# A change to a kernel

A Trainium2 kernel in Tile for eight cores. Each change is traced through the code before it is run; then its result is given, and at the end why.

## The inputs

From the reference program:

~~~python
kernel_name = 'mk_seq_postln_d1_jaxref_r4_66ff6c'
~~~

The reference program's inputs, by name, type and shape, before any split over the cores:

~~~text
L0_attn_hidden_states: bfloat16 [1, 2048, 512]
L0_attn_w_qa: bfloat16 [384, 512]
L0_attn_q_a_ln_w: bfloat16 [384]
L0_attn_w_qb: bfloat16 [3072, 384]
L0_attn_w_kva: bfloat16 [192, 512]
L0_attn_kv_a_ln_w: bfloat16 [128]
L0_attn_w_kvb: bfloat16 [4096, 128]
L0_attn_w_o: bfloat16 [512, 2048]
L0_ffn_weight: bfloat16 [512, 512]
L0_ffn_scale_weight: bfloat16 [512]
L0_ffn_bias: bfloat16 [512]
~~~

## The kernel

This version passes the check below.

~~~python
import numpy as np
import concourse.bass as bass
from concourse import mybir
F32 = mybir.dt.float32
BF16 = mybir.dt.bfloat16
ACT = mybir.ActivationFunctionType
ALU = mybir.AluOpType
AX = mybir.AxisListType
GROUPS = [list(range(8))]
def input_shard_spec():
    return {}
def _tables():
    import ml_dtypes
    inv_freq = 1.0 / 10000.0 ** (np.arange(0, 64, 2, dtype=np.float32) / 64)
    t = np.arange(2048, dtype=np.float32)
    fr = np.outer(t, inv_freq.astype(np.float32)).astype(np.float32)
    cos, sin = np.cos(fr), np.sin(fr)
    ktab = np.concatenate([cos, sin], axis=1).reshape(8, 2, 128, 64).transpose(0, 2, 1, 3).reshape(8, 128, 128)
    qtab = np.zeros((8, 2, 128, 256), np.float32)
    for i in range(8):
        rows = np.arange(256) * 8 + i
        c, s = cos[rows].T, sin[rows].T
        qtab[i] = np.concatenate([c, c, c, c], axis=0), np.concatenate([s, s, s, s], axis=0)
    k = np.arange(128)[:, None]
    j = np.arange(16)[None, :]
    mask = np.stack([(k <= 8 * j + i) for i in range(8)]).astype(np.float32)
    cmn = np.eye(128).astype(ml_dtypes.bfloat16)
    rank = np.broadcast_to(np.arange(8, dtype=np.float32)[:, None, None], (8, 128, 16))
    percore = np.concatenate([ktab, mask, rank, qtab[:, 0], qtab[:, 1]], axis=2).astype(ml_dtypes.bfloat16)
    return cmn, percore
def kernel(tc, ins, outs):
    nc = tc.nc
    cmn_np, percore_np = _tables()
    cmn_d = nc.inline_tensor(cmn_np, name="cmntab")
    percore_d = nc.inline_tensor(percore_np, name="coretab")
    x = ins["L0_attn_hidden_states"]
    w_qa, w_qb = ins["L0_attn_w_qa"], ins["L0_attn_w_qb"]
    w_kva, w_kvb, w_o = ins["L0_attn_w_kva"], ins["L0_attn_w_kvb"], ins["L0_attn_w_o"]
    q_ln, kv_ln = ins["L0_attn_q_a_ln_w"], ins["L0_attn_kv_a_ln_w"]
    f_w, f_s, f_b = ins["L0_ffn_weight"], ins["L0_ffn_scale_weight"], ins["L0_ffn_bias"]
    out = outs[0]
    FULL = 2048
    LMIN, LMAX = 2.0 ** -60, 2.0 ** 60
    SCALE = 192.0 ** -0.5
    with (
        tc.tile_pool(name="cst", bufs=1) as cst,
        tc.tile_pool(name="wrk", bufs=2) as wrk,
        tc.tile_pool(name="wr1", bufs=1) as wr1,
        tc.tile_pool(name="pp", bufs=3) as pp,
        tc.psum_pool(name="psS", bufs=4) as psS,
        tc.psum_pool(name="psO", bufs=2) as psO,
        tc.psum_pool(name="psM", bufs=1) as psM,
    ):
        xkv = cst.tile([128, 2, 512], BF16, name="xkv")
        wkva = cst.tile([128, 2, 512], BF16, name="wkva")
        cmn = cst.tile([128, 128], BF16, name="cmn")
        ident = cmn[:]
        xq = cst.tile([128, 2, 512], BF16, name="xq")
        wqa = cst.tile([128, 3, 512], BF16, name="wqa")
        ctab = cst.tile([128, 672], BF16, name="ctab")
        kt = ctab[:, 0:128].rearrange("p (b d) -> p b d", b=2)
        mk, rank_col, qcos, qsin = ctab[:, 128:144], ctab[:, 144:145], ctab[:, 160:416], ctab[:, 416:672]
        kvln = cst.tile([128, 128], BF16, name="kvln")
        qln = cst.tile([128, 3], BF16, name="qln")
        wqbn = cst.tile([128, 16, 384], BF16, name="wqbn")
        wqbp = cst.tile([128, 8, 384], BF16, name="wqbp")
        wkb = cst.tile([128, 16, 128], BF16, name="wkb")
        wvl = cst.tile([128, 2, 128], BF16, name="wvl")
        wol = cst.tile([128, 4, 256], BF16, name="wol")
        fw = cst.tile([128, 4, 512], BF16, name="fw")
        fs = cst.tile([128, 4], BF16, name="fs")
        fb = cst.tile([1, 512], BF16, name="fb")
        eps6 = cst.tile([128, 1], F32, name="eps6")
        eps5 = cst.tile([128, 1], F32, name="eps5")
        ones = cst.tile([128, 128], BF16, name="ones")
        warm = cst.tile([128, 512], BF16, name="warm")
        nc.scalar.preload_act_table_set("natural_log_exp_and_others")
        nc.vector.memset(ones[:], 1.0)
        nc.vector.memset(warm[:], 0.0)
        nc.vector.memset(eps6[:], 1e-6)
        nc.vector.memset(eps5[:], 1e-5)
        nc.sync.dma_start(out=wkva[:, 0, :], in_=w_kva[0:128, :])
        nc.sync.dma_start(out=wkva[0:64, 1, :], in_=w_kva[128:192, :])
        nc.gpsimd.dma_start(out=cmn[:], in_=cmn_d[:, :])
        nc.gpsimd.dma_start(out=kvln[:], in_=kv_ln[:].unsqueeze(0).partition_broadcast(128))
        nc.gpsimd.dma_start(out=qln[:], in_=q_ln[:].rearrange("(j p) -> p j", p=128))
        pid = nc.partition_id()
        xrow = x[0]
        xint = xrow.rearrange("(b p i) d -> i p b d", b=2, p=128, i=8)
        xblk = xrow.rearrange("(i b p) d -> i p b d", i=8, b=2, p=128)
        nc.sync.dma_start(out=xkv[:], in_=xblk[bass.ds(pid, 1)].squeeze(0))
        nc.sync.dma_start(out=wqa[:], in_=w_qa[:, :].rearrange("(j p) d -> p j d", p=128))
        nc.sync.dma_start(out=xq[:], in_=xint[bass.ds(pid, 1)].squeeze(0))
        nc.sync.dma_start(out=ctab[:], in_=percore_d[bass.ds(pid, 1)].squeeze(0))
        wqb3 = w_qb[:, :].rearrange("(h r) q -> r h q", r=192)
        wqbe = w_qb[:, :].rearrange("(p e r) q -> e r p q", e=2, r=192)
        wkvb3 = w_kvb[:, :].rearrange("(h r) q -> r h q", r=256)
        def load_heads(eng, lo, n):
            hs = slice(lo, lo + n)
            ps = slice(lo // 2, (lo + n) // 2)
            eng.dma_start(out=wqbn[:, hs, :], in_=wqb3[0:128, hs, :])
            eng.dma_start(out=wkb[:, hs, :], in_=wkvb3[0:128, hs, :])
            for e in range(2):
                eng.dma_start(out=wqbp[64 * e:64 * e + 64, ps, :], in_=wqbe[e, 128:192, ps, :])
        load_heads(nc.sync, 0, 4)
        load_heads(nc.sync, 4, 4)
        wt = psS.tile([128, 512], F32, name="S")
        for _ in range(9):
            nc.tensor.matmul(wt[:], lhsT=ones[:], rhs=warm[:], start=True, stop=True)
        def transpose_x(src, name):
            dst = cst.tile([128, 4, 256], BF16, name=name)
            for half in range(2):
                ps = psS.tile([128, 2, 256], BF16, name="S")
                for k in range(2):
                    for b in range(2):
                        c = 2 * half + k
                        nc.tensor.transpose(ps[:, k, b * 128:(b + 1) * 128], src[:, b, c * 128:(c + 1) * 128], ident)
                if half:
                    nc.scalar.copy(dst[:, 2:4], ps[:])
                else:
                    nc.vector.tensor_copy(dst[:, 0:2], ps[:])
            return dst
        wkvaT = cst.tile([128, 4, 192], BF16, name="wkvaT")
        ps = psO.tile([128, 4, 192], BF16, name="o")
        for k in range(4):
            nc.tensor.transpose(ps[:, k, 0:128], wkva[:, 0, k * 128:(k + 1) * 128], ident)
            nc.tensor.transpose(ps[:, k, 128:192], wkva[0:64, 1, k * 128:(k + 1) * 128], ident[0:64, 0:64])
        nc.vector.tensor_copy(wkvaT[:], ps[:])
        xkvT = transpose_x(xkv, "xkvT")
        kv = psO.tile([128, 2, 192], F32, name="o")
        for b in range(2):
            for k in range(4):
                nc.tensor.matmul(kv[:, b, :], lhsT=xkvT[:, k, b * 128:(b + 1) * 128], rhs=wkvaT[:, k, :],
                                 start=(k == 0), stop=(k == 3))
        ssk = wrk.tile([128, 2], F32, name="ssk")
        junk = wr1.tile([128, 128], F32, name="junk")
        for b in range(2):
            nc.scalar.activation(junk[:], kv[:, b, 0:128], ACT.Square, accum_out=ssk[:, b:b + 1])
        rk = wrk.tile([128, 2], F32, name="rk")
        nc.scalar.activation(rk[:], ssk[:], ACT.Ln, bias=eps6[:], scale=1.0 / 128)
        nc.scalar.activation(rk[:], rk[:], ACT.Exp, scale=-0.5)
        pay = cst.tile([128, 768], BF16, name="pay")
        payK = pay[:, 0:512].rearrange("p (a b k) -> p a b k", a=2, b=2)
        payV = pay[:, 512:768].rearrange("p (b v) -> p b v", b=2)
        t1 = wr1.tile([128, 2, 2, 32], F32, name="t1")
        t2 = wr1.tile([128, 2, 2, 32], F32, name="t2")
        kp = kv[:, :, 128:192].rearrange("p b (a d) -> p b a d", a=2)
        kh = wr1.tile([128, 2, 4, 32], BF16, name="kh")
        nc.vector.tensor_mul(t1[:], kp, kt[:, :, 0:32].unsqueeze(2).broadcast_to([128, 2, 2, 32]))
        nc.vector.tensor_mul(t2[:], kp, kt[:, :, 32:64].unsqueeze(2).broadcast_to([128, 2, 2, 32]))
        nc.vector.tensor_sub(kh[:, :, 0], t1[:, :, 0], t2[:, :, 1])
        nc.vector.tensor_add(kh[:, :, 1], t1[:, :, 1], t2[:, :, 0])
        nc.vector.tensor_add(kh[:, :, 2], t1[:, :, 1], t2[:, :, 0])
        nc.vector.tensor_sub(kh[:, :, 3], t2[:, :, 1], t1[:, :, 0])
        ps = psM.tile([128, 2, 128], BF16, name="m")
        for b in range(2):
            nc.tensor.transpose(ps[:, b, :], kh[:, b].rearrange("p a d -> p (a d)"), ident)
        nc.vector.tensor_copy(payK[:, 1], ps[:])
        ps = psM.tile([128, 2, 128], BF16, name="y")
        for b in range(2):
            nc.vector.scalar_tensor_tensor(payV[:, b, :], kv[:, b, 0:128], rk[:, b:b + 1], kvln[:], ALU.mult, ALU.mult)
            nc.tensor.transpose(ps[:, b, :], payV[:, b, :], ident)
        nc.vector.tensor_copy(payK[:, 0], ps[:])
        kvall = cst.tile([128, 8, 768], BF16, name="kvall")
        with tc.collective(replica_groups=GROUPS, shared_outs=[kvall[:]], sems=1) as cc:
            (recv,) = cc.sems
            inc = cc.remote_dma_broadcast_einops(kvall[:], pay[:], remote_sem=recv, repeat="R p f -> S p R f")
            with tc.issue_after(cc.last_trigger.ins):
                load_heads(nc.gpsimd, 8, 4)
                load_heads(nc.gpsimd, 12, 4)
                nc.gpsimd.dma_start(
                    out=wvl[:],
                    in_=w_kvb[:, :].rearrange("(i h r) q -> i r h q", i=8, h=2, r=256)[bass.ds(pid, 1)].squeeze(0)[128:256],
                )
                nc.gpsimd.dma_start(
                    out=wol[:],
                    in_=w_o[:, :].rearrange("(t p) (i c) -> i p t c", p=128, i=8)[bass.ds(pid, 1)].squeeze(0),
                )
                nc.gpsimd.dma_start(out=fs[:], in_=f_s[:].rearrange("(t p) -> p t", p=128))
                nc.gpsimd.dma_start(out=fb[:], in_=f_b[:].unsqueeze(0))
                nc.gpsimd.dma_start(out=fw[:], in_=f_w[:, :].rearrange("(t p) d -> p t d", p=128))
            cc.wait_inc(recv, inc, acquire=[kvall[:]])
        wqaT = cst.tile([128, 4, 384], BF16, name="wqaT")
        for j in range(3):
            ps = psS.tile([128, 4, 128], BF16, name="S")
            for k in range(4):
                nc.tensor.transpose(ps[:, k, :], wqa[:, j, k * 128:(k + 1) * 128], ident)
            (nc.vector.tensor_copy if j == 1 else nc.scalar.copy)(wqaT[:, :, j * 128:(j + 1) * 128], ps[:])
        xqT = transpose_x(xq, "xqT")
        sq = wr1.tile([128, 3, 256], BF16, name="sq")
        ssq = psM.tile([128, 256], F32, name="m")
        cqs = []
        for j in range(3):
            cq = psS.tile([128, 256], F32, name="S")
            cqs.append(cq)
            for k in range(4):
                nc.tensor.matmul(cq[:], lhsT=wqaT[:, k, j * 128:(j + 1) * 128], rhs=xqT[:, k, :],
                                 start=(k == 0), stop=(k == 3))
            nc.scalar.activation(sq[:, j], cq[:], ACT.Square)
        for j in range(3):
            nc.tensor.matmul(ssq[:], lhsT=ones[:], rhs=sq[:, j, :], start=(j == 0), stop=(j == 2))
        rq = wr1.tile([128, 256], F32, name="rq")
        nc.scalar.activation(rq[:], ssq[:], ACT.Ln, bias=eps6[:], scale=1.0 / 384)
        nc.scalar.activation(rq[:], rq[:], ACT.Exp, scale=-0.5)
        cqn = cst.tile([128, 3, 256], BF16, name="cqn")
        for j in range(3):
            nc.vector.scalar_tensor_tensor(cqn[:, j, :], cqs[j][:], qln[:, j:j + 1], rq[:], ALU.mult, ALU.mult)
        wc = cst.tile([128, 3, 16, 128], BF16, name="wc")
        wp = cst.tile([128, 3, 8, 128], BF16, name="wp")
        qn = cst.tile([128, 16, 256], BF16, name="qn")
        qp = cst.tile([128, 8, 2, 256], BF16, name="qp")
        qpv = qp[:].rearrange("d p e q -> d (p e) q")
        turn = [0]
        def bank(shape, dt, hot):
            turn[0] += 1
            names = ("m", "y") if not hot else ("m", "S", "y", "S")
            n = names[turn[0] % len(names)]
            return (psS if n == "S" else psM).tile(shape, dt, name=n)
        def proj_wp(g, hot):
            pt = bank([128, 2, 3, 128], BF16, hot)
            for p in range(2):
                for j in range(3):
                    nc.tensor.transpose(pt[:, p, j], wqbp[:, 2 * g + p, j * 128:(j + 1) * 128], ident)
            nc.vector.tensor_copy(wp[:, :, 2 * g:2 * g + 2, :].rearrange("c j p d -> c p j d"), pt[:])
        def proj_wc(h, hot):
            ps = bank([128, 3, 128], F32, hot)
            for j in range(3):
                nc.tensor.matmul(ps[:, j, :], lhsT=wqbn[:, h, j * 128:(j + 1) * 128], rhs=wkb[:, h, :], start=True,
                                 stop=True)
            (nc.vector.tensor_copy if h % 2 else nc.scalar.copy)(wc[:, :, h, :], ps[:])
        def proj_qp(g, hot):
            pe = bank([128, 2, 256], F32, hot)
            for p in range(2):
                for j in range(3):
                    nc.tensor.matmul(pe[:, p], lhsT=wp[:, j, 2 * g + p, :], rhs=cqn[:, j, :], start=(j == 0),
                                     stop=(j == 2))
            qe = wrk.tile([128, 2, 256], BF16, name="qe")
            nc.scalar.copy(qe[:], pe[:])
            for e in range(2):
                for d, tab in ((0, qcos), (1, qsin)):
                    nc.vector.tensor_mul(qp[64 * d:64 * d + 64, 2 * g:2 * g + 2, e, :], qe[64 * e:64 * e + 64],
                                         tab[64 * e:64 * e + 64].unsqueeze(1).broadcast_to([64, 2, 256]))
        def proj_qn(h, hot):
            pq = bank([128, 2, 256], F32, hot)
            for e in range(2):
                for j in range(3):
                    nc.tensor.matmul(pq[:, e, :], lhsT=wc[:, j, h + e, :], rhs=cqn[:, j, :], start=(j == 0),
                                     stop=(j == 2))
            (nc.vector.tensor_copy if (h // 2) % 2 else nc.scalar.copy)(qn[:, h:h + 2, :], pq[:])
        for g in range(2):
            proj_wp(g, True)
            for h in range(4):
                proj_wc(4 * g + h, True)
        for g in range(2):
            proj_qp(g, True)
            proj_qn(4 * g, True)
            proj_qn(4 * g + 2, True)
        woT = wr1.tile([128, 2, 512], BF16, name="Pn")
        wovl = cst.tile([128, 2, 512], BF16, name="wovl")
        wov = cst.tile([128, 16, 512], BF16, name="wov")
        fwT = cst.tile([128, 4, 512], BF16, name="fwT")
        fws = wr1.tile([128, 4, 512], BF16, name="far")
        def wo_t(h):
            ps = bank([128, 512], BF16, False)
            for t in range(4):
                nc.tensor.transpose(ps[:, t * 128:(t + 1) * 128], wol[:, t, h * 128:(h + 1) * 128], ident)
            nc.vector.tensor_copy(woT[:, h, :], ps[:])
        def wov_mm(h):
            ps = bank([128, 512], F32, False)
            nc.tensor.matmul(ps[:], lhsT=wvl[:, h, :], rhs=woT[:, h, :], start=True, stop=True)
            nc.vector.tensor_copy(wovl[:, h, :], ps[:])
        def wov_send():
            with tc.collective(replica_groups=GROUPS, shared_outs=[wov[:]], sems=1) as cc:
                (recv,) = cc.sems
                inc = cc.remote_dma_broadcast_einops(wov[:].rearrange("p (r h) d -> p r (h d)", r=8),
                                                     wovl[:].rearrange("p h d -> p (h d)"), remote_sem=recv,
                                                     repeat="R p f -> S p R f")
                cc.wait_inc(recv, inc, acquire=[wov[:]])
        def ffn_scale(t):
            nc.vector.tensor_scalar_mul(fws[:, t, :], fw[:, t, :], fs[:, t:t + 1])
        def ffn_t(k):
            ps = bank([128, 512], BF16, False)
            for t in range(4):
                nc.tensor.transpose(ps[:, t * 128:(t + 1) * 128], fws[:, t, k * 128:(k + 1) * 128], ident)
            nc.vector.tensor_copy(fwT[:, k, :], ps[:])
        fill = []
        for g in (2, 3):
            fill.append([lambda g=g: proj_wp(g, False)])
            for h in range(0, 4, 2):
                fill.append([lambda h=4 * g + h: proj_wc(h, False), lambda h=4 * g + h + 1: proj_wc(h, False)])
            fill.append([lambda g=g: proj_qp(g, False)])
            fill.append([lambda h=4 * g: proj_qn(h, False)])
            fill.append([lambda h=4 * g + 2: proj_qn(h, False)])
        fill.append([lambda: wo_t(0), lambda: wo_t(1)])
        fill.append([lambda: wov_mm(0), lambda: wov_mm(1), wov_send])
        for t in range(4):
            fill.append([lambda t=t: ffn_scale(t)])
        for t in range(4):
            fill.append([lambda t=t: ffn_t(t)])
        groups = [(1, (0, 1)), (1, (2, 3)), (0, (0, 1)), (0, (2,)), (0, (3,))]
        acc_t, o_t, oT_t, cnt_t, y_t, z_t = {}, {}, {}, {}, {}, {}
        def emit_scores(u):
            pair, quads, kb = u
            n = len(quads)
            q0 = max(0, 16 * (kb - 8 * pair))
            qs = slice(128 * pair + q0, 128 * pair + 128)
            KT = kvall[:, kb // 2, (kb % 2) * 128:(kb % 2) * 128 + 128]
            KP = kvall[:, kb // 2, 256 + (kb % 2) * 128:256 + (kb % 2) * 128 + 128]
            Ss = [psS.tile([128, 4, 128], F32, name="S") for _ in quads]
            for S, qd in zip(Ss, quads):
                nc.tensor.matmul(S[:, :, q0:], lhsT=KT, rhs=qn[:, 4 * qd:4 * qd + 4, qs], start=True, stop=False)
            for S, qd in zip(Ss, quads):
                nc.tensor.matmul(S[:, :, q0:], lhsT=KP, rhs=qpv[:, 4 * qd:4 * qd + 4, qs], start=False, stop=True)
            P = pp.tile([128, n, 4, 128], BF16, name="P%d" % n)
            for i, S in enumerate(Ss):
                nc.scalar.activation(P[:, i, :, q0:], S[:, :, q0:], ACT.Exp, scale=SCALE)
            if kb >= 8 * pair:
                Pd = P[:, :, :, q0:q0 + 16].rearrange("p g h q -> p (g h) q")
                nc.vector.tensor_mul(Pd, Pd, mk.unsqueeze(1).broadcast_to([128, 4 * n, 16]))
            return P
        def emit_pv(u, P):
            pair, quads, kb = u
            n = len(quads)
            q0 = max(0, 16 * (kb - 8 * pair))
            nkb = 8 * pair + 8
            V = kvall[:, kb // 2, 512 + (kb % 2) * 128:512 + (kb % 2) * 128 + 128]
            if kb == 0:
                acc_t[u[:2]] = wrk.tile([128, n, 4, 128], BF16, name="acc%d" % n)
                for qd in quads:
                    o_t[pair, qd] = psO.tile([128, 4, 128], F32, name="o")
            acc = acc_t[u[:2]]
            if kb == 0:
                nc.vector.tensor_copy(acc[:], P[:])
            else:
                nc.vector.tensor_add(acc[:, :, :, q0:], acc[:, :, :, q0:], P[:, :, :, q0:])
            for i, qd in enumerate(quads):
                nc.tensor.matmul(o_t[pair, qd][:, :, q0:], lhsT=V, rhs=P[:, i, :, q0:], start=(kb == 0),
                                 stop=(kb == nkb - 1), skip_group_check=True)
            if kb == nkb - 1:
                for i, qd in enumerate(quads):
                    finish_quad(pair, qd, acc[:, i])
        def o_proj(pair, oT, heads, first=False, last=False, again=False):
            if first:
                y_t[pair] = psM.tile([128, 512], F32, name="m" if again else "y")
                nc.tensor.matmul(y_t[pair][:], lhsT=ident, rhs=xq[:, pair, :], start=True, stop=False)
            for h in heads:
                nc.tensor.matmul(y_t[pair][:], lhsT=oT[:, h, :], rhs=wov[:, h, :], start=False,
                                 stop=(last and h == heads[-1]))
        def finish_quad(pair, qd, acc):
            if qd == 0:
                oT_t[pair] = wrk.tile([128, 16, 128], BF16, name="oT")
                cnt_t[pair] = wrk.tile([1, 4], F32, name="cnt")
            oT = oT_t[pair]
            tail = pair == 0 and qd == 3
            ob = o_t[pair, qd]
            if not tail:
                ob = wrk.tile([128, 4, 128], F32, name="ob")
                (nc.vector.tensor_copy if qd % 2 else nc.scalar.copy)(ob[:], o_t[pair, qd][:])
            lp = psM.tile([128, 4, 128], F32, name="m")
            nc.tensor.matmul(lp[:], lhsT=ones[:], rhs=acc, start=True, stop=True)
            lc = wrk.tile([128, 4, 128], F32, name="lc")
            nc.vector.tensor_scalar(lc[:], lp[:], LMIN, LMAX, ALU.max, ALU.min)
            ri = wrk.tile([128, 4, 128], F32, name="ri")
            nc.scalar.activation(ri[:], lc[:], ACT.Ln)
            nc.scalar.activation(ri[:], ri[:], ACT.Exp, scale=-1.0)
            bad = wr1.tile([1, 4, 128], F32, name="bad")
            nc.vector.scalar_tensor_tensor(bad[:], lp[0:1], 1.0, lc[0:1], ALU.mult, ALU.is_equal,
                                           accum_out=cnt_t[pair][:, qd:qd + 1])
            nc.vector.tensor_mul(oT[:, 4 * qd:4 * qd + 4, :], ob[:], ri[:])
            if pair == 0 and qd:
                o_proj(pair, oT, range(4 * qd - 4 if qd == 1 else 4 * qd, 4 * qd + 4), first=(qd == 1), last=(qd == 3))
            if qd == 3:
                if pair == 1:
                    o_proj(pair, oT, range(16), first=True, last=True)
                rest(pair)
                good_f = wrk.tile([1, 1], F32, name="good_f")
                nc.vector.reduce_sum(out=good_f[:], in_=cnt_t[pair][:], axis=AX.X)
                good = wrk.tile([1, 1], mybir.dt.int32, name="good")
                nc.vector.tensor_copy(good[:], good_f[:])
                z_t[pair] = z_t[pair], good
        def exact_attention(pair, oT):
            nk = 1024 * (pair + 1)
            far = wr1.tile([128, 1024], F32, name="far")
            nc.gpsimd.iota(far[:], pattern=[[1, 1024]], base=0, channel_multiplier=-8,
                           allow_small_or_imprecise_dtypes=True)
            rank_f = wrk.tile([128, 1], F32, name="rank_f")
            nc.vector.tensor_copy(rank_f[:], rank_col)
            nc.vector.tensor_scalar(far[:], far[:], rank_f[:], -3.0e38, ALU.is_gt, ALU.mult)
            for h in range(16):
                qs = slice(128 * pair, 128 * pair + 128)
                Sx = wr1.tile([128, 2048], F32, name="Sx")
                for c in range(2 * pair + 2):
                    S = psS.tile([128, 512], F32, name="S")
                    r = 2 * c
                    nc.tensor.matmul(S[:], lhsT=qn[:, h, qs], rhs=kvall[:, r:r + 2, 0:256], start=True, stop=False)
                    nc.tensor.matmul(S[:], lhsT=qpv[:, h, qs], rhs=kvall[:, r:r + 2, 256:512], start=False, stop=True)
                    dst = Sx[:, 512 * c:512 * c + 512]
                    if c >= 2 * pair:
                        nc.vector.tensor_add(dst, S[:], far[:, 512 * (c - 2 * pair):512 * (c - 2 * pair) + 512])
                    else:
                        nc.vector.tensor_copy(dst, S[:])
                m = wrk.tile([128, 1], F32, name="mx")
                nc.vector.reduce_max(out=m[:], in_=Sx[:, 0:nk], axis=AX.X)
                nc.vector.tensor_scalar_sub(Sx[:, 0:nk], Sx[:, 0:nk], m[:])
                l = wrk.tile([128, 1], F32, name="lx")
                nc.scalar.activation(Sx[:, 0:nk], Sx[:, 0:nk], ACT.Exp, scale=SCALE, accum_out=l[:])
                nc.vector.reciprocal(l[:], l[:])
                Pn = wr1.tile([128, 2048], BF16, name="Pn")
                nc.vector.tensor_scalar_mul(Pn[:, 0:nk], Sx[:, 0:nk], l[:])
                o = psO.tile([128, 4, 128], F32, name="o")
                for c in range(nk // 512):
                    tp = psM.tile([128, 4, 128], BF16, name="m")
                    for b in range(4):
                        nc.tensor.transpose(tp[:, b, :], Pn[:, 512 * c + 128 * b:512 * c + 128 * b + 128], ident)
                    PT = wrk.tile([128, 4, 128], BF16, name="PT")
                    nc.vector.tensor_copy(PT[:], tp[:])
                    for b in range(4):
                        kb = 4 * c + b
                        nc.tensor.matmul(o[:, 0, :], lhsT=kvall[:, kb // 2, 512 + (kb % 2) * 128:640 + (kb % 2) * 128],
                                         rhs=PT[:, b, :], start=(kb == 0), stop=(kb == nk // 128 - 1))
                nc.vector.tensor_copy(oT[:, h, :], o[:, 0, :])
        def layer_norm(y, o):
            st = wrk.tile([128, 6], F32, name="bnst")
            mv = wrk.tile([128, 2], F32, name="bnmv")
            rs = wrk.tile([128, 1], F32, name="bnrs")
            nc.vector.bn_stats(st[:], y)
            nc.vector.bn_aggr(mv[:], st[:])
            nc.scalar.activation(rs[:], mv[:, 1:2], ACT.Ln, bias=eps5[:])
            nc.scalar.activation(rs[:], rs[:], ACT.Exp, scale=-0.5)
            nc.vector.tensor_scalar(o[:], y, mv[:, 0:1], rs[:], ALU.subtract, ALU.mult)
        def rest(pair, again=False):
            if not again:
                z_t[pair] = wrk.tile([128, 512], BF16, name="zo")
            zo = z_t[pair][0] if again else z_t[pair]
            zp = psS.tile([128, 512], F32, name="S") if again else psM.tile([128, 512], F32, name="m")
            nc.tensor.matmul(zp[:], lhsT=ones[0:1, :], rhs=fb[:], start=True, stop=False)
            x1 = wrk.tile([128, 512], BF16, name="x1")
            layer_norm(y_t[pair][:], x1)
            nc.tensor.matmul(zp[:], lhsT=ident, rhs=x1[:], start=False, stop=False)
            ps = psS.tile([128, 4, 128], BF16, name="S")
            for k in range(4):
                nc.tensor.transpose(ps[:, k, :], x1[:, k * 128:(k + 1) * 128], ident)
            x1T = wrk.tile([128, 4, 128], BF16, name="x1T")
            nc.vector.tensor_copy(x1T[:], ps[:])
            for k in range(4):
                nc.tensor.matmul(zp[:], lhsT=x1T[:, k, :], rhs=fwT[:, k, :], start=False, stop=(k == 3))
            layer_norm(zp[:], zo)
        def deliver(pair):
            zo, good = z_t[pair]
            rv = nc.values_load(good[:], min_val=0, max_val=2048)
            with tc.If(rv < FULL):
                exact_attention(pair, oT_t[pair])
                o_proj(pair, oT_t[pair], range(16), first=True, last=True, again=True)
                rest(pair, again=True)
            zall = wr1.tile([128, 8, 512], BF16, name="zall")
            with tc.collective(replica_groups=GROUPS, shared_outs=[zall[:]], sems=1) as cc:
                (recv,) = cc.sems
                inc = cc.remote_dma_broadcast_einops(zall[:], zo[:], remote_sem=recv, repeat="R p f -> S p R f")
                cc.wait_inc(recv, inc, acquire=[zall[:]])
            nc.sync.dma_start(
                out=out[0].rearrange("(b p i) d -> b p i d", b=2, p=128, i=8)[pair], in_=zall[:]
            )
        prev = None
        for gi, (pair, quads) in enumerate(groups):
            for kb in range(8 * pair + 8):
                u = (pair, quads, kb)
                P = emit_scores(u)
                if prev is not None:
                    emit_pv(*prev)
                prev = (u, P)
                if gi == 0 or fill:
                    for _ in range(2 if gi == 0 and kb % 2 else 1):
                        for f in (fill.pop(0) if fill and not (gi == 0 and kb == 0) else ()):
                            f()
                if gi == 3 and kb == 0:
                    deliver(1)
        emit_pv(*prev)
        deliver(0)
~~~

## The check

Each version is built for the chip and then run in the instruction-level simulator with its race detector on. The run must end, and the outputs must be finite and agree with the reference within bounds. A version can fail by a data race, a semaphore race, a deadlock, NaN or inf, wrong values, a read of memory that it has not written, or a refusal by the build. The simulator fills memory that was never written with NaN and refuses most reads of bytes that still belong to an earlier tile. Tile gives a tile its slot at its first write; tiles of one tag take their slots in the order in which the code first writes them, while other ready work may be reordered; a deadlock over slots is found when the kernel is built.

## Change 1, to the kernel above

~~~diff
--- before.py
+++ after.py
@@ -448,7 +448,7 @@
         def deliver(pair):
             zo, good = z_t[pair]
             rv = nc.values_load(good[:], min_val=0, max_val=2048)
-            with tc.If(rv < FULL):
+            with tc.If(rv < FULL, preferred_fallthrough_block=False):
                 exact_attention(pair, oT_t[pair])
                 o_proj(pair, oT_t[pair], range(16), first=True, last=True, again=True)
                 rest(pair, again=True)
@@ -472,7 +472,7 @@
                     for _ in range(2 if gi == 0 and kb % 2 else 1):
                         for f in (fill.pop(0) if fill and not (gi == 0 and kb == 0) else ()):
                             f()
-                if gi == 3 and kb == 0:
+                if gi == 2 and kb == 5:
                     deliver(1)
         emit_pv(*prev)
         deliver(0)
~~~

### Trace

1. The diff, hunk by hunk.
   - Hunk 1: `tc.If(rv < FULL)` gains `preferred_fallthrough_block=False`. No buffer, shape or index changes.
   - Hunk 2: `deliver(1)` moves from `gi == 3 and kb == 0` to `gi == 2 and kb == 5`. It carries `values_load`, the If body (with tags `far`, `Sx`, `S`, `Pn`, `o`, `m`, `PT`, `oT` and others, and `rest`'s tiles), the `zall` collective and the store of `out[...][1]`.

2. Hunk 1. By its name the keyword selects which branch falls through in the instruction stream. The condition and the body stay as they were, so both paths compute the same thing. Whether the builder takes the keyword is not decided by any printed line, so no fault is claimed here.

3. Hunk 2, is pair 1 ready? Groups 0 and 1 are pair 1, with kb 0..15. The last `emit_pv` of group 1 runs one trip late, at gi=2, kb=0, through `emit_pv(*prev)`. With `kb == nkb - 1` = 15 it calls `finish_quad(1, 2)` and `finish_quad(1, 3)`. The `qd == 3` branch runs `rest(1)` and sets `z_t[pair] = z_t[pair], good`. At kb=5 `zo, good = z_t[1]` therefore unpacks properly. This closes.

4. Are `wov`, `fwT`, `far` and `Pn` settled? `fill` has 2·6 + 2 + 4 + 4 = 22 entries. In group 0, kb=0 pops none, and kb 1..15 offers 8·2 + 7 = 23 pops. The list is empty before group 1, so `fws` (tag `far`) and `woT` (tag `Pn`) have had their last reads. This closes.

5. What is live at gi=2, kb=5? Group 2 is `(0, (0, 1))` with nkb = 8.
   - gi=2, kb=0: `emit_pv` finishes group 1. The `ob` copies read `o_t[1,2]` and `o_t[1,3]`, which frees both slots of `psO` tag `o` (bufs=2).
   - gi=2, kb=1: `emit_pv` for kb=0 makes `o_t[0,0]` and `o_t[0,1]` and writes them with `start=(kb == 0)`. Both `o` slots are taken.
   - gi=2, kb=5: `emit_scores` for kb=5, then `emit_pv` for kb=4 (q0=64), then `deliver(1)`.
   - Still to come on those two tiles: PV for kb=5, 6 and 7, then the `ob` copies in `finish_quad(0,0)` and `finish_quad(0,1)`, all after `deliver(1)` in the code. The last are emitted at gi=3, kb=0.

6. What does the If body ask of tag `o`? `exact_attention` does `o = psO.tile([128, 4, 128], F32, name="o")` for each h and first writes it by `nc.tensor.matmul(o[:, 0, :], ...)`. At h=0 that first write needs a third slot where bufs=2. It has to wait until `o_t[0,0]` or `o_t[0,1]` is released. That the branch may be untaken at run time does not help, because slots are assigned to its instructions when the kernel is built.

7. Can the scheduler escape by bringing the release forward, ahead of the If?
   - Release of `o_t[0,0]` needs PV kb=7, which reads P of kb=7, which comes from S tiles of kb=7 (tag `S`).
   - Tiles of one tag are first written in code order. The body's `S = psS.tile([128, 512], F32, name="S")` stands before the scores of kb=6 and kb=7, so those must follow the body's S tiles.
   - The If is scheduled as one unit that outside work cannot enter, so scores kb=6 and kb=7 come after the whole body.
   - The body cannot complete without its `o` slot.

   The cycle is: body `o` → `ob` copy of `o_t[0,0]` or `o_t[0,1]` → PV kb=7 → S of kb=7 → the body. No ordering resolves it.

8. Would the old place have met this? At gi=3, kb=0 `emit_pv` of group 2, kb=7 runs first. Both `ob` copies are emitted before `deliver(1)`, and `o_t[0,2]` is first written only at gi=3, kb=1. Both `o` slots could be free for the body there, so the count agrees with bufs=2.

9. Other tags at the new place. `y_t[0]` does not exist yet, since `o_proj(first=True)` for pair 0 comes in `finish_quad(0,1)`. The `again` path uses `m`, whose earlier users (`lp`, `zp`) are finished. The S tiles of kb=5 are released by their Exp activations, emitted before the If. `oT` has two slots and only pair 1 holds one. No further fault is found. `zall` and the output store still cover only pair 1's rows.

10. Weighing. The keyword is a layout matter as far as the printed lines show. The moved call puts a third `o` tile between the first write and the last read of two live `o` tiles, and tag order on `S` keeps the release behind the If. This holds on every schedule and is met while slots are assigned, before any run. The forecast is a slot deadlock found at the build.

Verdict before the run: it deadlocks (chance of passing: 3 in 100).

### Result

The version deadlocked.

~~~text
concourse.bass_interp.DeadlockException: Deadlock detected!
Tile o_1235 (needed by I-1204, BassTileConditionalBlock from kernel.py::451) is waiting for a slot of tag 'o' (without tag= or offset=, a tile's tag is its name) of pool 'psO' (bufs=2); all of that tag's slots are held by o_1133, o_1134.
If the tiles on a line above must be live at the same time, raise bufs= for their tag or give some of them another tag.
Core 0, ins I-2398, InstRemoteDMABroadcastHostgenTriggerAnt from kernel.py::458 deadlocked waiting for instruction I-2394, InstTensorScalarPtr from kernel.py::430 to complete in instruction I-2398
Core 0, ins I-2399, InstRemoteWaitInc from kernel.py::459 deadlocked waiting for instruction I-2398, InstRemoteDMABroadcastHostgenTriggerAnt from kernel.py::458 to complete in instruction I-2399
Core 0, ins I-2400, InstDMACopy from kernel.py::460 deadlocked waiting for instruction I-2399, InstRemoteWaitInc from kernel.py::459 to complete in instruction I-2400
Core 0, ins I-2403, InstMatmult from kernel.py::311 deadlocked waiting for instruction I-2377, InstMatmult from kernel.py::442 to start in instruction I-2403
Core 0, ins I-2404, InstMatmult from kernel.py::311 deadlocked waiting for instruction I-2403, InstMatmult from kernel.py::311 to start in instruction I-2404
Core 0, ins I-2405, InstMatmult from kernel.py::313 deadlocked waiting for instruction I-2377, InstMatmult from kernel.py::442 to start in instruction I-2405
Core 0, ins I-2405, InstMatmult from kernel.py::313 deadlocked waiting for instruction I-2403, InstMatmult from kernel.py::311 to start in instruction I-2405
Core 0, ins I-2406, InstMatmult from kernel.py::313 deadlocked waiting for instruction I-2404, InstMatmult from kernel.py::311 to start in instruction I-2406
Core 0, ins I-2408, InstActivation from kernels/tile_own_21cdd5872
~~~

## Trying a fix

Steps 5 to 7 found it: o_1133 and o_1134 are o_t[0,0] and o_t[0,1], and o_1235 is the first o of exact_attention in If I-1204. The body needs a free bank; tag y of psM has one at both deliver calls, so kb == 5 can stay.

~~~diff
--- before.py
+++ after.py
@@ -408,5 +408,5 @@
                 Pn = wr1.tile([128, 2048], BF16, name="Pn")
                 nc.vector.tensor_scalar_mul(Pn[:, 0:nk], Sx[:, 0:nk], l[:])
-                o = psO.tile([128, 4, 128], F32, name="o")
+                o = psM.tile([128, 4, 128], F32, name="y")
                 for c in range(nk // 512):
                     tp = psM.tile([128, 4, 128], BF16, name="m")
~~~

The layer_norm of rest(1) is the last read of y_t[1] before the If, and y_t[0] is first written in finish_quad(0, 1), so y is free throughout the body; deliver(0) follows rest(0). The tile keeps 2 KiB per partition, so PSUM stays at 4 + 2 + 2 = 8 banks. One slot serves the heads in turn, while tp and the repeated y_t stay on m. A further tag held across the If is the remaining risk, and it looks small. Chance of passing: 91 in 100.

The patched version passed the check.

The passing run confirms that the body builds with its `o` tile on tag `y` while `if gi == 2 and kb == 5:` and the keyword stay; the keyword was not tested alone, and the patched version was not run on a chip. The patch cures the fault. It gives up the second slot that let one head's `o` overlap the next. By the code, `gi == 2 and kb == 0` would also find both `o` slots releasable.

## Why change 1 failed

The deciding rule is that a tag has `bufs` slots and that an If body needs its slots at build time as part of one scheduled unit, whether or not the branch is taken. The message gives the tag and its count; the code gives the two live tiles. In the passing kernel `gi == 3 and kb == 0` protected the line, since both `ob` copies stood before `deliver(1)`.

On a chip. The build stops while the instructions are being ordered, so no program exists and nothing reaches a chip.

The trace in hindsight. The forecast was right. Steps 5, 6 and 7 decide the case and hold: the two live tiles, the third request, and the release that stays behind the If.

Recounted: `fill` holds 6 + 6 + 2 + 4 + 4 = 22 entries against 23 offered pops, and PV at the call is kb=4 with q0=64.

Step 2 left `preferred_fallthrough_block=False` open. The patched version differs from the failing one only in the `o` line, so it keeps both the keyword and the new call place. Its pass shows that the two together are accepted by the check once the body takes no slot of tag `o`. The cycle of step 7 rests on printed lines and the stated tag order.

To carry over. When a call that contains an If body is moved, list the tiles still awaiting their last read at the new place and count, for each tag the body allocates, whether `bufs` leaves the slots that the body needs. Where it does not, check whether a release can be scheduled ahead of the body, because the body is scheduled as one unit even if its branch is not taken at run time. It is a deadlock when every such release depends on work that must follow the body.
